# A change to a kernel

A Trainium2 kernel in raw Bass. Each change is traced through the code before it is run; then its result is given, and at the end why.

## The inputs

From the reference program:

~~~python
kernel_name = 'mk_gnn_resnorm_d2_gnn_r8_069c86'
~~~

The reference program's inputs, by name, type and shape:

~~~text
x: float32 [1250, 512]
src: int32 [21250]
dst: int32 [21250]
L0_gnn_W: float32 [512, 512]
L0_gnn_a: float32 [1024, 1]
L0_gnn_base_w: float32 [512, 512]
L0_gnn_spline_w: float32 [512, 512, 8]
L1_gnn_W1: float32 [512, 512]
L1_gnn_b1: float32 [512]
L1_gnn_W2: float32 [512, 512]
L1_gnn_b2: float32 [512]
L1_gnn_gamma: float32 [512]
L1_gnn_beta: float32 [512]
~~~

## The kernel

This version passes the check below. Parts that the changes do not touch are left out, as marked.

~~~python
import concourse.bass as bass
from concourse import mybir
from contextlib import ExitStack
F32 = mybir.dt.float32
R32 = mybir.dt.float32r
F16 = mybir.dt.float16
U16 = mybir.dt.uint16
I32 = mybir.dt.int32
ALU = mybir.AluOpType
ACT = mybir.ActivationFunctionType
AX = mybir.AxisListType
N = 1250
F = 512
P = 125
J = N // P
FT = F // 128
E = 21250
KC = E // P
CPB = KC // J
SLACK = 2
NB = 6
CH = 3
W = 418
NP = CH * W
EROWS = 85
EH = KC // EROWS
NS = 8
GRID_STEP = 2.0 / 5
GRID_0 = -3 * GRID_STEP - 1.0
SLOPE = 0.2
ABSENT = 1e30
EPS = 1e-5
HALF = J // 2
HW = HALF * P
STEPS = FT * (NS + 1)
IOTA = N + 2 * P
def at_least(eng, sem, value):
    if isinstance(value, int) and value <= 0:
        return
    eng.wait_ge(sem, value)
class CountingSemaphores:
    def __init__(self, sem, kind):
        self.onehot_ready = sem(kind + "_onehot_ready")
        self.chunks_summed = sem(kind + "_chunks_summed")
        self.block_taken = sem(kind + "_block_taken")
        self.turned = sem(kind + "_turned")
        self.turn_taken = sem(kind + "_turn_taken")
        self.masked = sem(kind + "_masked")
        self.max_ready = sem(kind + "_max_ready")
def pipeline(steps, *parts):
    for slot in range(-max(lead for lead, _ in parts), steps):
        for lead, part in parts:
            if 0 <= slot + lead < steps:
                part(slot + lead)
def gnn_kernel(nc, x, src, dst, W0, a0, base_w, spline_w, W1, b1, W2, b2, gamma, beta, out):
    ctx = ExitStack()
    with ctx:
        def keep(name, shape, dt):
            return ctx.enter_context(nc.sbuf_tensor(name, shape, dt))
        def region(name, size, *lives):
            made = []
            for life in lives:
                with ExitStack() as stack:
                    made += [stack.enter_context(nc.sbuf_tensor(*t)) for t in life]
            keep(name, [128, size // 4], F32)
            return made
        def sem(name):
            return ctx.enter_context(nc.semaphore(name))
        x_f = keep("x_f", [P, J, F], F32)
        crc = keep("crc", [P, J, NP], U16)
        ident = keep("ident", [128, 128], F32)
        ones = keep("ones", [128, 128], F32)
        ones_r = keep("ones_r", [128, 128], R32)
        ec = keep("ec", [P, 2, KC + 4], F32)
        st = keep("st", [P, 2, J], F32)
        wa = keep("wa", [128, 2, FT], F32)
# ... lines 77 to 85 left out
        stats = keep("stats", [P, J, 6], F32)
        mv = keep("mv", [P, J, 2], F32)
        rstd = keep("rstd", [P, J], F32)
        bstats = keep("bstats", [128, FT, CH, 6], F32)
        bmv = keep("bmv", [128, FT, 2], F32)
        bsc = keep("bsc", [128, FT, 2], F32)
        (oh_src, oh_dst, stage, iota, w_st,
         raw0, base0, raw1, base1, w1h, w1l, w2h, w2l) = region(
            "place_1", 36864,
            [("oh_src", [P, NB, NP], F16), ("oh_dst", [P, NB, 2 * P], F16), ("stage", [P, NP], F32),
             ("iota", [P, IOTA], F16), ("w_st", [128, FT, F], F32)],
            [("raw0", [128, FT, 1024], F32), ("base0", [128, FT, 128], F32),
             ("raw1", [128, FT, 1024], F32), ("base1", [128, FT, 128], F32)],
            [("w1h", [128, FT, F], R32), ("w1l", [128, FT, F], R32),
             ("w2h", [128, FT, F], R32), ("w2l", [128, FT, F], R32)])
        (dgn, ct, vb, ab, bb, sb_, w12, a1) = region(
            "place_2", 25088,
            [("dgn", [P, 2, J, P], F32)],
            [("ct", [P, J, NP], U16)],
            [("vb", [128, 2, HW], F32), ("ab", [128, 3, HW], F32), ("bb", [128, 2, HW], F32),
             ("sb_", [128, 3, HW], F32)],
            [("w12", [128, 2, FT, F], F32), ("a1", [128, FT, W], F32)])
        (pen, tm, t_b, wk, ph, pl, wh, wl, bh, bl, a1h, a1l, ch, ch2, cl) = region(
            "place_3", 20096,
# ... lines 110 to 115 left out
        (s_b, zm_b, m_b, u_b, cb, hh, hl) = region(
            "place_4", 15072,
            [("s_b", [P, NP], F32), ("zm_b", [P, NP], F32), ("m_b", [P, NP], F32)],
            [("u_b", [128, 2, HW], F32), ("cb", [128, 3, HW], F32)],
            [("hh", [128, FT, W], R32), ("hl", [128, FT, W], R32)])
        (xh, xl, raw2, base2, raw3, base3, x1h, x1l) = region(
            "place_5", 40960,
            [("xh", [P, J, F], R32), ("xl", [P, J, F], R32)],
            [("raw2", [128, FT, 1024], F32), ("base2", [128, FT, 128], F32),
             ("raw3", [128, FT, 1024], F32), ("base3", [128, FT, 128], F32)],
            [("x1h", [P, J, F], R32), ("x1l", [P, J, F], R32)])
        (e_i, e_f, a_row, dga, junk, lob, hib, viol, agg, zt) = region(
            "place_6", 20096,
            [("e_i", [EROWS, 2, EH * P], I32), ("e_f", [EROWS, 2, EH * P], F32),
             ("a_row", [1, 2 * F], F32), ("dga", [128, 2, FT, 128], F32), ("junk", [128, 2, F], F32),
             ("lob", [P, KC + 18], F32), ("hib", [P, KC + 18], F32), ("viol", [P, KC + 2], F32)],
            [("agg", [128, FT, NP], F32)],
            [("zt", [128, FT, NP], F32)])
        raws = [raw0, raw1, raw2, raw3]
        bases = [base0, base1, base2, base3]
        ps = ctx.enter_context(nc.psum_tensor("ps", [128, 8, 512], F32))
        edges_in = sem("edges_in"); x_in = sem("x_in"); w_in = sem("w_in"); a_in = sem("a_in")
        cols_in = sem("cols_in"); raw_in = [sem(f"raw{i}_in") for i in range(FT)]; w12_in = sem("w12_in")
        consts = sem("consts"); consts_v = sem("consts_v"); edges_f = sem("edges_f"); edges_t = sem("edges_t")
        edges_ready = sem("edges_ready")
        a_wide = sem("a_wide"); wa_ready = sem("wa_ready"); dga_ready = sem("dga_ready")
        wa_wide = sem("wa_wide"); st_ready = sem("st_ready"); dgn_ready = sem("dgn_ready")
        st_wide = sem("st_wide"); st_rows = sem("st_rows"); viol_step = sem("viol_step")
        viol_sum = sem("viol_sum"); flag_ready = sem("flag_ready")
        x_hi_ready = sem("x_hi_ready"); x_lo_ready = sem("x_lo_ready")
        fast, slow = CountingSemaphores(sem, "fast"), CountingSemaphores(sem, "slow")
        mx_ready = sem("mx_ready"); zm_step = sem("zm_step"); zm_wide = sem("zm_wide")
        zm_row = sem("zm_row"); m_row = sem("m_row"); diag_added = sem("diag_added")
        low = sem("low"); leaky = sem("leaky"); shifted = sem("shifted"); exped = sem("exped")
        p_ready = sem("p_ready"); p_hi = sem("p_hi"); p_lo = sem("p_lo"); p_used = sem("p_used")
        den_step = sem("den_step"); rden_ready = sem("rden_ready"); den_sum = sem("den_sum"); agg_ready = sem("agg_ready")
# ... lines 152 to 164 left out
        PSW = [(3 * par, 3 * par + 3) for par in range(2)]
        def wide(par):
            return ps[0:P, PSW[par][0]:PSW[par][1], 0:W]
        def rows(t):
            return t.rearrange("p (c w) -> p c w", w=W)
        ROUNDS = ((0, 4), (4, 8), (8, J))
        def turn_block(pe, sems, b, r0, apart=1):
            at_least(pe, sems.block_taken, b + 1)
            for r, (lo, hi) in enumerate(ROUNDS):
                bank = 6 + (r0 + r) % 2
                at_least(pe, sems.turn_taken, 3 * b + r - apart)
                for n, rt in enumerate(range(lo, hi)):
                    last = pe.transpose(ps[0:P, bank, n * P:(n + 1) * P], stage[:, rt * P:(rt + 1) * P],
                                        ident[0:P, 0:P])
                last.then_inc(sems.turned, 1)
        def take_block(act, sems, b, summed, par):
            at_least(act, sems.chunks_summed, summed)
            at_least(act, sems.turned, 3 * b)
            act.activation(rows(stage[:, :]), wide(par), ACT.Copy)
            act.activation(ct[:, bass.ds(b, 1), :].rearrange("p o (c w) -> p (o c) w", w=W), wide(par),
                           ACT.Copy).then_inc(sems.block_taken, 1)
        def take_turned(act, sems, b, r0):
            for r, (lo, hi) in enumerate(ROUNDS):
                bank = 6 + (r0 + r) % 2
                at_least(act, sems.turned, 3 * b + r + 1)
                bankv = ps[0:P, bank, 0:(hi - lo) * P].rearrange("p (n c) -> p n c", c=P)
                act.activation(crc[:, lo:hi, bass.ds(b * P, P)], bankv, ACT.Copy)
                if r == 0:
                    at_least(act, sems.masked, b)
                act.activation(pen[:, lo:hi, :], bankv, ACT.Relu, bias=absent[0:P, :],
                               scale=-ABSENT).then_inc(sems.turn_taken, 1)
        def mask_block(pool, sems, b):
            at_least(pool, sems.turn_taken, 3 * (b + 1))
            at_least(pool, sems.max_ready, b)
            trow = t_b[:, bass.ds(b * P, P)].rearrange("p (o c) -> p o c", o=1).broadcast_to([P, J, P])
            pool.tensor_tensor(tm[:, :, :], trow, pen[:, :, :], ALU.subtract).then_inc(sems.masked, 1)
        def max_block(dve, sems, b):
            at_least(dve, sems.masked, b + 1)
            dve.tensor_reduce(mxb[:, :, bass.ds(b, 1)], tm[:, :, :], AX.X, ALU.max).then_inc(sems.max_ready, 1)
        def chunk_free(b, m):
            if m >= NB:
                return CPB * b + m - NB + 3
            if isinstance(b, int) and b == 0:
                return (0, 0, 0, 0, 1, 2)[m]
            before = (12, 13, 14, 15, 16, 11)[m]
            return CPB * (b - 1) + before + 3
        def each_pair(eng, body):
            body(0, True, False)
            with eng.Fori(1, J // 2 - 1) as i:
                body(i, False, False)
            body(J // 2 - 1, False, True)
        FIRST_SLOT = 4
        SUMMED = KC + SLACK
        def widths(c):
            return min(W, N - c * W)
        def chunk(c):
            return slice(c * W, (c + 1) * W)
        def diagonal(dve, diag, col, p, tiles):
            eye = ident[0:p, 0:p].rearrange("p (o c) -> p o c", o=1).broadcast_to([p, tiles, p])
            val = col.rearrange("p (t o) -> p t o", o=1).broadcast_to([p, tiles, p])
            return dve.tensor_tensor(diag, eye, val, ALU.mult)
        def layer_stats(dve, ready, stat, var, h):
            for j in range(h * HALF, (h + 1) * HALF):
                dve.wait_ge(ready, j + 1)
                dve.bn_stats(stats[:, j, :], x_f[:, j, :]).then_inc(stat, 1)
            for j in range(h * HALF, (h + 1) * HALF):
                dve.wait_ge(stat, j + 1)
                dve.bn_aggr(mv[:, j, :], stats[:, j, :]).then_inc(var, 1)
        def layer_std(act, var, std, h):
            act.wait_ge(var, (h + 1) * HALF)
            act.activation(rstd[:, h * HALF:(h + 1) * HALF], mv[:, h * HALF:(h + 1) * HALF, 1], ACT.Sqrt,
                           bias=eps[0:P, :]).then_inc(std, 1)
        def layer_scale(dve, std, step, ready, h):
            half = slice(h * HALF, (h + 1) * HALF)
            dve.wait_ge(std, h + 1)
            dve.reciprocal(rstd[:, half], rstd[:, half]).then_inc(step, 1)
            dve.wait_ge(step, h + 1)
            for j in range(h * HALF, (h + 1) * HALF):
                dve.tensor_scalar(x_f[:, j, :], x_f[:, j, :], mv[:, j, 0:1], rstd[:, j:j + 1],
                                  ALU.subtract, ALU.mult).then_inc(ready, 1)
        def skip_first(part):
            return lambda q: part(q) if q else None
        def spline(q):
            return q - q // (NS + 1) - 1
        def is_silu(q):
            return q % (NS + 1) == 0
        def each_block(eng, body):
            body(0)
            with eng.Fori(1, J) as b:
                body(b)
        block = ctx.enter_context(nc.Block())
        @block.sync
        def _(sp):
            for i, v in enumerate((src, dst)):
                sp.dma_start(e_i[:, i, :], v.rearrange("(q w) -> q w", w=EH * P)).then_inc(edges_in, 16)
            sp.dma_start(a_row[:, :], a0.rearrange("n o -> o n")).then_inc(a_in, 16)
            sp.dma_start(w_st[:, :, :], W0.rearrange("(t p) o -> p t o", p=128)).then_inc(w_in, 16)
            sp.dma_start(x_f[:, :, :], x.rearrange("(j p) f -> p j f", p=P)).then_inc(x_in, 16)
            for i, v in enumerate((b1, b2, gamma, beta)):
                sp.dma_start(cols[:, i, :], v.rearrange("(t p) -> p t", p=128),
                             allow_slow_non_contiguous=True
                             ).then_inc(cols_in, 16)
            sw = spline_w.rearrange("(t p) i c -> p t (i c)", p=128)
            bw = base_w.rearrange("(t p) i -> p t i", p=128)
            def load_raw(it):
                sp.dma_start(raws[it][:, :, :], sw[:, :, it * 1024:(it + 1) * 1024]).then_inc(raw_in[it], 16)
                sp.dma_start(bases[it][:, :, :], bw[:, :, it * 128:(it + 1) * 128]).then_inc(raw_in[it], 16)
            sp.wait_ge(zm_row, 1)
            load_raw(0)
            load_raw(1)
            sp.wait_ge(p_used, CH * J)
            load_raw(2)
            load_raw(3)
            sp.wait_ge(basis_lo, 2 * STEPS)
            for i, v in enumerate((W1, W2)):
                sp.dma_start(w12[:, i, :, :], v.rearrange("(t p) o -> p t o", p=128)).then_inc(w12_in, 16)
            ov = out.rearrange("(j p) f -> p j f", p=P)
            for h in range(2):
                sp.wait_ge(out_ready, (h + 1) * HALF)
                sp.dma_start(ov[:, h * HALF:(h + 1) * HALF, :],
                             x_f[:, h * HALF:(h + 1) * HALF, :]).then_inc(stored, 16)
            sp.wait_ge(stored, 32)
        @block.gpsimd
        def _(pool):
            pool.memset(ident[:, :], 0.0).then_inc(consts, 1)
            pool.memset(ones[:, :], 1.0).then_inc(consts, 1)
            pool.wait_ge(consts, 2)
            pool.affine_select(out=ident[:, :], in_=ident[:, :], compare_op=ALU.not_equal, fill=1.0, base=0,
                               pattern=[[-1, 128]], channel_multiplier=1).then_inc(consts, 1)
            pool.iota(iota[:, :], [[1, IOTA]], base=0, channel_multiplier=0,
                      allow_small_or_imprecise_dtypes=True)
            pool.memset(ec[:, :, KC:], -1.0)
            pool.memset(crc[:, :, N:], 0)
            pool.memset(absent[:, :], ABSENT)
            pool.memset(eps[:, :], EPS)
            pool.memset(s_b[:, N:], 0.0)
            pool.memset(zm_b[:, N:], 0.0)
            pool.memset(lob[:, 0:SLACK], 0.0)
            pool.iota(lob[:, SLACK:SLACK + KC], [[P, J], [0, CPB]], base=0, channel_multiplier=0,
                      allow_small_or_imprecise_dtypes=True)
            pool.iota(hib[:, 0:(J + 1) * CPB], [[P, J + 1], [0, CPB]], base=P, channel_multiplier=0,
                      allow_small_or_imprecise_dtypes=True)
            for c in range(NS):
                last = pool.memset(knot[:, c:c + 1], -float(c + 2))
            last.then_inc(consts, 1)
            pool.wait_ge(x_hi_ready, 1)
            pool.tensor_tensor(xl[:, :, :], x_f[:, :, :], xh[:, :, :].bitcast(F32), ALU.subtract)\
                .then_inc(x_lo_ready, 1)
            pool.wait_ge(st_rows, 2)
            def pair(i, first, last):
                for par in range(2):
                    mask_block(pool, fast, 2 * i + par)
            each_pair(pool, pair)
            pool.wait_ge(flag_ready, 1)
            general = pool.value_load(flag[0:1, 0:1], min_val=0, max_val=1)
            with pool.If(general != 0):
                each_block(pool, lambda b: mask_block(pool, slow, b))
                pool.nop()
            def low_part(q):
                pool.wait_ge(p_hi, q + 1)
                at_least(pool, p_used, q - 1)
                pool.tensor_tensor(pl[:, q % 2, :], wk[:, q % 5, :], ph[:, q % 2, :].bitcast(F32),
                                   ALU.subtract).then_inc(p_lo, 1)
            pipeline(CH * J, (1, low_part))
            def basis_sum(q):
                if not is_silu(q):
                    pool.wait_ge(cubed, spline(q) + 1)
                    pool.tensor_tensor(sb_[:, q % 3, :], sb_[:, q % 3, :], bb[:, spline(q) % 2, :],
                                       ALU.add).then_inc(basis, 1)
            def basis_low(q):
                pool.wait_ge(basis_hi, q + 1)
                at_least(pool, step_used, q - 1)
                pool.tensor_tensor(bl[:, q % 2, :], sb_[:, q % 3, :], bh[:, q % 2, :].bitcast(F32),
                                   ALU.subtract).then_inc(basis_lo, 1)
            pipeline(2 * STEPS, (1, basis_low), (2, basis_sum))
            def hidden_low(c, t):
                pool.wait_ge(a1_hi, c * FT + t + 1)
                at_least(pool, m2_sum, c)
                pool.tensor_tensor(a1l[:, t, :], a1[:, t, :], a1h[:, t, :].bitcast(F32),
                                   ALU.subtract).then_inc(a1_lo, 1)
            for j in range(J):
                pool.wait_ge(x1_hi, j + 1)
                pool.tensor_tensor(x1l[:, j, :], x_f[:, j, :], x1h[:, j, :].bitcast(F32),
                                   ALU.subtract).then_inc(x1_lo, 1)
            for c in range(CH):
                for t in range(FT):
                    hidden_low(c, t)
        @block.scalar
        def _(act):
            act.wait_ge(consts, 4)
            act.activation(ones_r[:, :], ones[:, :], ACT.Copy).then_inc(consts_v, 1)
            act.wait_ge(x_in, 16)
            act.activation(xh[:, :, :], x_f[:, :, :], ACT.Copy).then_inc(x_hi_ready, 1)
            for i, row in enumerate((s_b, t_b)):
                act.wait_ge(st_wide, i + 1)
                for c in range(CH):
                    last = act.activation(row[:, c * W:c * W + widths(c)], ps[0:P, 3 * i + c, 0:widths(c)], ACT.Copy)
                last.then_inc(st_rows, 1)
            def pair(i, first, last):
                for par in range(2):
                    b = 2 * i + par
                    if not (first and par == 0):
                        take_turned(act, fast, b - 1, 1 - par)
                    take_block(act, fast, b, CPB * (b + 1) + SLACK, par)
            each_pair(act, pair)
            take_turned(act, fast, J - 1, 1)
            act.wait_ge(flag_ready, 1)
            general = act.value_load(flag[0:1, 0:1], min_val=0, max_val=1)
            with act.If(general != 0):
                def general_block(b):
                    take_block(act, slow, b, KC * (b + 1), 0)
                    take_turned(act, slow, b, 0)
# ... lines 377 to 382 left out
            def high_part(q):
                act.wait_ge(p_ready, q + 1)
                at_least(act, p_used, q - 1)
                act.activation(ph[:, q % 2, :], wk[:, q % 5, :], ACT.Copy).then_inc(p_hi, 1)
            def exponential(q):
                act.wait_ge(shifted, q + 1)
                act.activation(wk[:, q % 5, :], wk[:, q % 5, :], ACT.Exp).then_inc(exped, 1)
            pipeline(CH * J, (1, high_part), (3, exponential))
            def distance(q):
                if not is_silu(q):
                    n = spline(q)
                    act.wait_ge(u_ready, n // NS + 1)
                    at_least(act, clipped, n - 1)
                    act.activation(vb[:, n % 2, :], u_b[:, n // NS % 2, :], ACT.Abs,
                                   bias=knot[:, n % NS:n % NS + 1]).then_inc(dist, 1)
            def square(q):
                at_least(act, basis_lo, q - 2)
# ... lines 400 to 409 left out
            def weight_high(q):
                act.wait_ge(w_turned, q + 1)
                at_least(act, step_used, q - 1)
                act.activation(wh[:, q % 2, :], ps[:, 5 + q % 2, :], ACT.Copy).then_inc(w_hi, 1)
            def basis_high(q):
                if is_silu(q):
                    act.wait_ge(silu_ready, q // (NS + 1) + 1)
                else:
                    act.wait_ge(basis, spline(q) + 1)
                at_least(act, step_used, q - 1)
                act.activation(bh[:, q % 2, :], sb_[:, q % 3, :], ACT.Copy).then_inc(basis_hi, 1)
            Q = 2 * STEPS
# ... lines 422 to 432 left out
            def count_high(q):
                at_least(act, c_used, q - 1)
                act.activation(ch[:, q % 2, :], crc[:, q % J, chunk(q // J)], ACT.Copy).then_inc(c_hi, 1)
            def h_high(c):
                for t in range(FT):
                    act.wait_ge(c_used, (c + 1) * J)
                    at_least(act, m1_sum, c * FT)
                    act.activation(hh[:, t, :], ps[:, t, 0:W], ACT.Copy).then_inc(h_hi, 1)
            def hidden(c, t):
                act.wait_ge(m1_sum, c * FT + t + 1)
                at_least(act, a1_lo, (c - 1) * FT + t + 1)
                at_least(act, m2_sum, c * FT)
                act.activation(a1[:, t, :], ps[:, 4 + t, 0:W], ACT.Relu, bias=cols[:, 0, t:t + 1]).then_inc(a1_ready, 1)
            def hidden_high(c, t):
                act.wait_ge(a1_ready, c * FT + t + 1)
                act.activation(a1h[:, t, :], a1[:, t, :], ACT.Copy).then_inc(a1_hi, 1)
            def take_z(c):
                for t in range(FT):
                    act.wait_ge(m2_sum, c * FT + t + 1)
                    act.activation(zt[:, t, chunk(c)], ps[:, 4 + t, 0:W], ACT.Identity,
                                   bias=cols[:, 1, t:t + 1]).then_inc(z_ready, 1)
            def wide_counts_high(c):
                with act.If(general != 0):
                    for j in range(J):
                        at_least(act, wide_used, c * J + j)
                        act.activation(ch2[:, :], crc[:, j, chunk(c)], ACT.Copy).then_inc(wide_hi, 1)
                    act.nop()
# ... lines 460 to 497 left out
        def _(dve):
            dve.wait_ge(edges_in, 32)
            dve.tensor_copy(e_f[:, :, :], e_i[:, :, :]).then_inc(edges_f, 1)
            dve.wait_ge(edges_t, 1)
            dve.wait_ge(consts, 4)
            for i in range(2):
                last = dve.tensor_copy(ec[:, i, 0:KC].rearrange("p (q h) -> p h q", h=EH),
                                       ps[0:P, 7, i * KC:(i + 1) * KC].rearrange("p (h q) -> p h q", h=EH))
            last.then_inc(edges_ready, 1)
            dve.wait_ge(edges_ready, 1)
            dve.tensor_tensor(viol[:, 0:KC], ec[:, 1, 0:KC], lob[:, 0:KC], ALU.is_lt).then_inc(viol_step, 1)
            dve.wait_ge(viol_step, 1)
            dve.tensor_tensor(lob[:, 0:KC], ec[:, 1, 0:KC], hib[:, SLACK:SLACK + KC], ALU.is_ge).then_inc(viol_step, 1)
            dve.wait_ge(viol_step, 2)
            dve.tensor_tensor(viol[:, 0:KC], viol[:, 0:KC], lob[:, 0:KC], ALU.add).then_inc(viol_step, 1)
            dve.wait_ge(viol_step, 3)
            dve.tensor_reduce(viol[:, KC:KC + 1], viol[:, 0:KC], AX.X, ALU.max).then_inc(viol_step, 1)
            dve.wait_ge(w_in, 16)
            dve.wait_ge(a_wide, 1)
            for i in range(2):
                for k in range(FT):
                    n = i * FT + k
                    at_least(dve, wa_ready, n - 1)
                    dve.tensor_tensor_reduce(out=junk[:, n % 2, :], in0=w_st[:, k, :], in1=ps[:, i, :],
                                             scale=1.0, scalar=0.0, op0=ALU.mult, op1=ALU.add,
                                             accum_out=wa[:, i, k:k + 1]).then_inc(wa_ready, 1)
            dve.wait_ge(wa_ready, 2 * FT)
            for i in range(2):
                diagonal(dve, dga[:, i, :, :], wa[:, i, :], 128, FT).then_inc(dga_ready, 1)
            dve.wait_ge(viol_sum, 1)
            dve.tensor_scalar(flag[:, :], ps[0:1, 7, 500:501], 1.0, None, ALU.min).then_inc(flag_ready, 1)
            dve.wait_ge(wa_wide, 1)
            dve.wait_ge(x_in, 16)
            for i in range(2):
                for j in range(J):
                    n = i * J + j
                    at_least(dve, st_ready, n - 1)
                    dve.tensor_tensor_reduce(out=junk[0:P, n % 2, :], in0=x_f[:, j, :], in1=ps[0:P, 2 + i, :],
                                             scale=1.0, scalar=0.0, op0=ALU.mult, op1=ALU.add,
                                             accum_out=st[:, i, j:j + 1]).then_inc(st_ready, 1)
            dve.wait_ge(st_ready, 2 * J)
            for i in range(2):
                diagonal(dve, dgn[:, i, :, :], st[:, i, :], P, J).then_inc(dgn_ready, 1)
            def onehot(sems, k, slot, window, width):
                dve.tensor_scalar(oh_src[:, slot, :], iota[:, 0:NP], ec[:, 0, bass.ds(k, 1)], None, ALU.is_equal)
                dve.tensor_scalar(oh_dst[:, slot, 0:width], iota[:, bass.ds(window * P, width)],
                                  ec[:, 1, bass.ds(k, 1)], None, ALU.is_equal).then_inc(sems.onehot_ready, 1)
            for k in range(SLACK):
                onehot(fast, k, FIRST_SLOT + k, 0, P)
            def pair(i, first, last):
                for par in range(2):
                    b = 2 * i + par
                    for m in range(CPB):
                        at_least(dve, fast.chunks_summed, chunk_free(b, m))
                        onehot(fast, CPB * b + m + SLACK, m % NB, b, P if m < CPB - 2 * SLACK else 2 * P)
                        if m == 3 and not first:
                            max_block(dve, fast, b - 2)
            each_pair(dve, pair)
            max_block(dve, fast, J - 2)
            max_block(dve, fast, J - 1)
            general = dve.value_load(flag[0:1, 0:1], min_val=0, max_val=1)
            with dve.If(general != 0):
                dve.wait_ge(fast.chunks_summed, SUMMED)
                def general_block(b):
                    at_least(dve, slow.chunks_summed, KC * b)
                    onehot(slow, 0, 0, b, P)
                    with dve.Fori(1, KC) as k:
                        dve.wait_ge(slow.chunks_summed, KC * b + k)
                        onehot(slow, k, 0, b, P)
                    max_block(dve, slow, b)
                each_block(dve, general_block)
                dve.wait_ge(slow.max_ready, J)
                dve.wait_ge(slow.turn_taken, 3 * J)
                dve.nop()
            dve.wait_ge(fast.max_ready, J)
            dve.wait_ge(fast.turn_taken, 3 * J)
            dve.tensor_reduce(mx[:, :], mxb[:, :, :], AX.X, ALU.max).then_inc(zm_step, 1)
            dve.wait_ge(zm_step, 1)
            dve.tensor_tensor(mx[:, :], mx[:, :], st[:, 0, :], ALU.add).then_inc(zm_step, 1)
            dve.wait_ge(zm_step, 2)
            diagonal(dve, tm[:, :, :], mx[:, :], P, J).then_inc(zm_step, 1)
            for rt in range(J):
                last = dve.tensor_tensor(crc[:, rt, rt * P:(rt + 1) * P], crc[:, rt, rt * P:(rt + 1) * P],
                                         ident[0:P, 0:P], ALU.add)
            last.then_inc(diag_added, 1)
            dve.wait_ge(zm_row, 1)
            dve.scalar_tensor_tensor(m_b[:, :], zm_b[:, :], SLOPE, zm_b[:, :], ALU.mult, ALU.max).then_inc(m_row, 1)
            def lower(q):
                at_least(dve, p_lo, q - 4)
                dve.scalar_tensor_tensor(wk[:, q % 5, :], s_b[:, chunk(q // J)], st[:, 1, q % J:q % J + 1],
                                         zm_b[:, chunk(q // J)], ALU.add, ALU.min).then_inc(low, 1)
            def leak(q):
                dve.wait_ge(low, q + 1)
                dve.scalar_tensor_tensor(wk[:, q % 5, :], wk[:, q % 5, :], SLOPE, wk[:, q % 5, :],
                                         ALU.mult, ALU.max).then_inc(leaky, 1)
            def shift(q):
                dve.wait_ge(leaky, q + 1)
                dve.tensor_tensor(wk[:, q % 5, :], wk[:, q % 5, :], m_b[:, chunk(q // J)],
                                  ALU.subtract).then_inc(shifted, 1)
            def weigh(q):
                dve.wait_ge(exped, q + 1)
                dve.tensor_tensor(wk[:, q % 5, :], wk[:, q % 5, :], ct[:, q % J, chunk(q // J)],
                                  ALU.mult).then_inc(p_ready, 1)
            def position(n):
                at_least(dve, dist, NS * (n - 1))
                g, it = n // FT, n % FT
                dve.tensor_scalar(u_b[:, n % 2, :], agg[:, it, g * HW:(g + 1) * HW], 1.0 / GRID_STEP,
                                  -GRID_0 / GRID_STEP, ALU.mult, ALU.add).then_inc(u_ready, 1)
# ... lines 606 to 621 left out
            def clip(q):
                if not is_silu(q):
                    n = spline(q)
                    dve.wait_ge(dist, n + 1)
                    at_least(dve, cubed, n - 2)
                    dve.tensor_scalar(ab[:, n % 3, :], vb[:, n % 2, :], 2.0, 0.0, ALU.subtract, ALU.min)
                    dve.tensor_scalar(cb[:, n % 3, :], vb[:, n % 2, :], 1.0, 0.0, ALU.subtract, ALU.min)\
                       .then_inc(clipped, 1)
# ... lines 630 to 637 left out
            def weight_low(q):
                dve.wait_ge(w_hi, q + 1)
                dve.tensor_tensor(wl[:, q % 2, :], ps[:, 5 + q % 2, :], wh[:, q % 2, :].bitcast(F32),
                                  ALU.subtract).then_inc(w_lo, 1)
            def add_x(g):
                dve.wait_ge(step_used, (g + 1) * STEPS)
                for n in range(HALF):
                    j = g * HALF + n
                    dve.tensor_tensor(x_f[:, j, :], ps[0:P, n, :], x_f[:, j, :], ALU.add).then_inc(added, 1)
            Q = 2 * STEPS
            weight_low(0)
            def first_half(q):
                if q == STEPS - 1:
                    add_x(0)
                if q == STEPS + 5:
                    layer_stats(dve, added, ln_stat, ln_var, 0)
                if q == STEPS + 12:
                    layer_scale(dve, ln_std, ln_rstd, x1_ready, 0)
# ... lines 656 to 664 left out
            def batch_stats(c):
                for t in range(FT):
                    dve.wait_ge(z_ready, c * FT + t + 1)
                    dve.bn_stats(bstats[:, t, c, :], zt[:, t, c * W:c * W + widths(c)]).then_inc(bn_stat, 1)
# ... lines 669 to 698 left out
            for h in range(2):
                for n in range(HALF):
                    j = h * HALF + n
                    dve.wait_ge(z_turned, j + 1)
                    dve.scalar_tensor_tensor(x_f[:, j, :], x_f[:, j, :], 2.0, ps[0:P, j % 4, :], ALU.mult,
                                             ALU.add).then_inc(out_added, 1)
                layer_stats(dve, out_added, out_stat, out_var, h)
                layer_scale(dve, out_std, out_rstd, out_ready, h)
        @block.tensor
        def _(pe):
            pe.wait_ge(consts, 4)
            pe.wait_ge(edges_f, 1)
            for i in range(2):
                for h in range(EH):
# ... lines 713 to 720 left out
            pe.wait_ge(viol_step, 4)
            pe.wait_ge(edges_ready, 1)
            pe.matmul(ps[0:1, 7, 500:501], viol[:, KC:KC + 1], ones[0:P, 0:1], start=True, stop=True)\
              .then_inc(viol_sum, 1)
            for i in range(2):
                pe.wait_ge(dga_ready, i + 1)
                last = pe.matmul(ps[0:P, 2 + i, :], ones[:, 0:P], dga[:, i, :, :].rearrange("p t c -> p (t c)"),
                                 start=True, stop=True)
            last.then_inc(wa_wide, 1)
            def spread(diag, bank):
                for c in range(CH):
                    last = pe.matmul(ps[0:P, bank + c, 0:widths(c)], ones[0:P, 0:P],
                                     diag[:, c * W:c * W + widths(c)], start=True, stop=True)
                return last
            for i in range(2):
                pe.wait_ge(dgn_ready, i + 1)
                spread(dgn[:, i, :, :].rearrange("p j c -> p (j c)"), 3 * i).then_inc(st_wide, 1)
            def count(slot, off, par, start, stop):
                for c in range(CH):
                    last = pe.matmul(ps[0:P, 3 * par + c, 0:W], oh_dst[:, slot, off:off + P],
                                     oh_src[:, slot, chunk(c)], start=start, stop=stop)
                return last
            pe.wait_ge(st_rows, 2)
            for k in range(SLACK):
                pe.wait_ge(fast.onehot_ready, k + 1)
                count(FIRST_SLOT + k, 0, 0, k == 0, False).then_inc(fast.chunks_summed, 1)
            def pair(i, first, last):
                for par in range(2):
                    b = 2 * i + par
                    for m in range(CPB):
                        pe.wait_ge(fast.onehot_ready, CPB * b + m + SLACK + 1)
                        op = count(m % NB, 0, par, False, m == CPB - 1)
                        if m >= CPB - 2 * SLACK and not (last and par == 1):
                            if m == CPB - 2 * SLACK:
                                at_least(pe, fast.block_taken, b)
                            op = count(m % NB, P, 1 - par, m == CPB - 2 * SLACK, False)
                        op.then_inc(fast.chunks_summed, 1)
                        if m == 5 and not (first and par == 0):
                            turn_block(pe, fast, b - 1, 1 - par)
            each_pair(pe, pair)
            turn_block(pe, fast, J - 1, 1)
            pe.wait_ge(flag_ready, 1)
            general = pe.value_load(flag[0:1, 0:1], min_val=0, max_val=1)
            with pe.If(general != 0):
                pe.wait_ge(fast.block_taken, J)
                pe.wait_ge(fast.turn_taken, 3 * J)
                def general_block(b):
                    at_least(pe, slow.block_taken, b)
                    pe.wait_ge(slow.onehot_ready, KC * b + 1)
                    count(0, 0, 0, True, False).then_inc(slow.chunks_summed, 1)
                    with pe.Fori(1, KC - 1) as k:
                        pe.wait_ge(slow.onehot_ready, KC * b + k + 1)
                        count(0, 0, 0, False, False).then_inc(slow.chunks_summed, 1)
                    pe.wait_ge(slow.onehot_ready, KC * (b + 1))
                    count(0, 0, 0, False, True).then_inc(slow.chunks_summed, 1)
                    turn_block(pe, slow, b, 0, 0)
                each_block(pe, general_block)
                pe.nop()
            pe.wait_ge(zm_step, 3)
            spread(tm[:, :, :].rearrange("p j c -> p (j c)"), 0).then_inc(zm_wide, 1)
            pe.wait_ge(x_lo_ready, 1)
            pe.wait_ge(consts_v, 1)
            pe.wait_ge(zm_row, 1)
            for q in range(CH * J):
                c, j = q // J, q % J
                pe.wait_ge(p_lo, q + 1)
                start, stop = j == 0, j == J - 1
# ... lines 788 to 812 left out
            Q = 2 * STEPS
# ... lines 814 to 867 left out
            def hidden_layer(c):
                layer(c, w1h, w1l, hh, hl, h_lo,
                      lambda t: at_least(pe, z_ready, (c - 1) * FT + t + 1), m1_sum)
            def output_layer(c):
                layer(c, w2h, w2l, a1h, a1l, a1_lo,
                      lambda t: at_least(pe, a1_ready, c * FT + t + 1), m2_sum)
# ... lines 874 to 889 left out
_INS = ["x", "src", "dst", "L0_gnn_W", "L0_gnn_a", "L0_gnn_base_w", "L0_gnn_spline_w", "L1_gnn_W1", "L1_gnn_b1",
        "L1_gnn_W2", "L1_gnn_b2", "L1_gnn_gamma", "L1_gnn_beta"]
def kernel(**inputs):
# ... lines 893 to 898 left out
    for name in _INS:
        a = _np.ascontiguousarray(inputs[name])
        arrays[f"in_{name}"] = a
        args.append(nc.dram_tensor(f"in_{name}", a.shape, _mybir.dt.from_np(a.dtype), kind="ExternalInput").ap())
    args.append(nc.dram_tensor("out_0", (N, F), _mybir.dt.float32, kind="ExternalOutput").ap())
# ... lines 904 to 907 left out
~~~

## The check

Each version is built for the chip and then run in the instruction-level simulator with its race detector on. The run must end, and the outputs must be finite and agree with the reference within bounds. A version can fail by a data race, a semaphore race, a deadlock, NaN or inf, wrong values, a read of memory that it has not written, or a refusal by the build. The simulator fills memory that was never written with NaN and refuses most reads of bytes that still belong to an earlier tile.

## Change 1, to the kernel above

~~~diff
--- before.py
+++ after.py
@@ -67,7 +67,6 @@
         def sem(name):
             return ctx.enter_context(nc.semaphore(name))
         x_f = keep("x_f", [P, J, F], F32)
-        crc = keep("crc", [P, J, NP], U16)
         ident = keep("ident", [128, 128], F32)
         ones = keep("ones", [128, 128], F32)
         ones_r = keep("ones_r", [128, 128], R32)
@@ -89,18 +88,22 @@
         bstats = keep("bstats", [128, FT, CH, 6], F32)
         bmv = keep("bmv", [128, FT, 2], F32)
         bsc = keep("bsc", [128, FT, 2], F32)
-        (oh_src, oh_dst, stage, iota, w_st,
+        (e_i, e_f, a_row, dga, crc) = region(
+            "place_0", 25088,
+            [("e_i", [EROWS, 2, EH * P], I32), ("e_f", [EROWS, 2, EH * P], F32),
+             ("a_row", [1, 2 * F], F32), ("dga", [128, 2, FT, 128], F32)],
+            [("crc", [P, J, NP], U16)])
+        (oh_src, oh_dst, stage, iota, w_st, off,
          raw0, base0, raw1, base1, w1h, w1l, w2h, w2l) = region(
             "place_1", 36864,
             [("oh_src", [P, NB, NP], F16), ("oh_dst", [P, NB, 2 * P], F16), ("stage", [P, NP], F32),
-             ("iota", [P, IOTA], F16), ("w_st", [128, FT, F], F32)],
+             ("iota", [P, IOTA], F16), ("w_st", [128, FT, F], F32), ("off", [P, NP], F16)],
             [("raw0", [128, FT, 1024], F32), ("base0", [128, FT, 128], F32),
              ("raw1", [128, FT, 1024], F32), ("base1", [128, FT, 128], F32)],
             [("w1h", [128, FT, F], R32), ("w1l", [128, FT, F], R32),
              ("w2h", [128, FT, F], R32), ("w2l", [128, FT, F], R32)])
-        (dgn, ct, vb, ab, bb, sb_, w12, a1) = region(
+        (ct, vb, ab, bb, sb_, w12, a1) = region(
             "place_2", 25088,
-            [("dgn", [P, 2, J, P], F32)],
             [("ct", [P, J, NP], U16)],
             [("vb", [128, 2, HW], F32), ("ab", [128, 3, HW], F32), ("bb", [128, 2, HW], F32),
              ("sb_", [128, 3, HW], F32)],
@@ -124,10 +127,9 @@
             [("raw2", [128, FT, 1024], F32), ("base2", [128, FT, 128], F32),
              ("raw3", [128, FT, 1024], F32), ("base3", [128, FT, 128], F32)],
             [("x1h", [P, J, F], R32), ("x1l", [P, J, F], R32)])
-        (e_i, e_f, a_row, dga, junk, lob, hib, viol, agg, zt) = region(
+        (junk, wab, dgn, lob, hib, viol, agg, zt) = region(
             "place_6", 20096,
-            [("e_i", [EROWS, 2, EH * P], I32), ("e_f", [EROWS, 2, EH * P], F32),
-             ("a_row", [1, 2 * F], F32), ("dga", [128, 2, FT, 128], F32), ("junk", [128, 2, F], F32),
+            [("junk", [128, 2, F], F32), ("wab", [P, 2, F], F32), ("dgn", [P, J, P], F32),
              ("lob", [P, KC + 18], F32), ("hib", [P, KC + 18], F32), ("viol", [P, KC + 2], F32)],
             [("agg", [128, FT, NP], F32)],
             [("zt", [128, FT, NP], F32)])
@@ -140,9 +142,10 @@
         edges_ready = sem("edges_ready")
         a_wide = sem("a_wide"); wa_ready = sem("wa_ready"); dga_ready = sem("dga_ready")
         wa_wide = sem("wa_wide"); st_ready = sem("st_ready"); dgn_ready = sem("dgn_ready")
+        row_taken = sem("row_taken"); wab_ready = sem("wab_ready"); product = sem("product"); onehot_act = sem("onehot_act"); off_ready = sem("off_ready")
         st_wide = sem("st_wide"); st_rows = sem("st_rows"); viol_step = sem("viol_step")
         viol_sum = sem("viol_sum"); flag_ready = sem("flag_ready")
-        x_hi_ready = sem("x_hi_ready"); x_lo_ready = sem("x_lo_ready")
+        crc_padded = sem("crc_padded"); x_hi_ready = sem("x_hi_ready"); x_lo_ready = sem("x_lo_ready")
         fast, slow = CountingSemaphores(sem, "fast"), CountingSemaphores(sem, "slow")
         mx_ready = sem("mx_ready"); zm_step = sem("zm_step"); zm_wide = sem("zm_wide")
         zm_row = sem("zm_row"); m_row = sem("m_row"); diag_added = sem("diag_added")
@@ -184,6 +187,8 @@
             act.activation(ct[:, bass.ds(b, 1), :].rearrange("p o (c w) -> p (o c) w", w=W), wide(par),
                            ACT.Copy).then_inc(sems.block_taken, 1)
         def take_turned(act, sems, b, r0):
+            if isinstance(b, int) and b == 0:
+                act.wait_ge(crc_padded, 1)
             for r, (lo, hi) in enumerate(ROUNDS):
                 bank = 6 + (r0 + r) % 2
                 at_least(act, sems.turned, 3 * b + r + 1)
@@ -196,8 +201,10 @@
         def mask_block(pool, sems, b):
             at_least(pool, sems.turn_taken, 3 * (b + 1))
             at_least(pool, sems.max_ready, b)
+            mask_block_on(pool, b).then_inc(sems.masked, 1)
+        def mask_block_on(eng, b):
             trow = t_b[:, bass.ds(b * P, P)].rearrange("p (o c) -> p o c", o=1).broadcast_to([P, J, P])
-            pool.tensor_tensor(tm[:, :, :], trow, pen[:, :, :], ALU.subtract).then_inc(sems.masked, 1)
+            return eng.tensor_tensor(tm[:, :, :], trow, pen[:, :, :], ALU.subtract)
         def max_block(dve, sems, b):
             at_least(dve, sems.masked, b + 1)
             dve.tensor_reduce(mxb[:, :, bass.ds(b, 1)], tm[:, :, :], AX.X, ALU.max).then_inc(sems.max_ready, 1)
@@ -213,6 +220,7 @@
             with eng.Fori(1, J // 2 - 1) as i:
                 body(i, False, False)
             body(J // 2 - 1, False, True)
+        SHARED = (7, 15)
         FIRST_SLOT = 4
         SUMMED = KC + SLACK
         def widths(c):
@@ -294,7 +302,6 @@
             pool.iota(iota[:, :], [[1, IOTA]], base=0, channel_multiplier=0,
                       allow_small_or_imprecise_dtypes=True)
             pool.memset(ec[:, :, KC:], -1.0)
-            pool.memset(crc[:, :, N:], 0)
             pool.memset(absent[:, :], ABSENT)
             pool.memset(eps[:, :], EPS)
             pool.memset(s_b[:, N:], 0.0)
@@ -307,13 +314,28 @@
             for c in range(NS):
                 last = pool.memset(knot[:, c:c + 1], -float(c + 2))
             last.then_inc(consts, 1)
-            pool.wait_ge(x_hi_ready, 1)
-            pool.tensor_tensor(xl[:, :, :], x_f[:, :, :], xh[:, :, :].bitcast(F32), ALU.subtract)\
-                .then_inc(x_lo_ready, 1)
-            pool.wait_ge(st_rows, 2)
+            def products(n0, n1):
+                for n in range(n0, n1):
+                    i, j = (1, n) if n < J else (0, n - J)
+                    at_least(pool, st_ready, n - 1)
+                    pool.tensor_tensor(junk[0:P, n % 2, :], x_f[:, j, :], wab[:, i, :], ALU.mult)\
+                        .then_inc(product, 1)
+            pool.wait_ge(wab_ready, 1)
+            products(0, J)
+            pool.wait_ge(edges_f, 1)
+            pool.wait_ge(wa_wide, 1)
+            pool.memset(crc[:, :, N:], 0).then_inc(crc_padded, 1)
+            pool.wait_ge(st_rows, 1)
             def pair(i, first, last):
                 for par in range(2):
-                    mask_block(pool, fast, 2 * i + par)
+                    b = 2 * i + par
+                    if not (last and par == 1):
+                        mask_block(pool, fast, b)
+                    if first:
+                        products(J + par * HALF, J + (par + 1) * HALF)
+                    pool.wait_ge(x_hi_ready, b + 1)
+                    pool.tensor_tensor(xl[:, bass.ds(b, 1), :], x_f[:, bass.ds(b, 1), :],
+                                       xh[:, bass.ds(b, 1), :].bitcast(F32), ALU.subtract).then_inc(x_lo_ready, 1)
             each_pair(pool, pair)
             pool.wait_ge(flag_ready, 1)
             general = pool.value_load(flag[0:1, 0:1], min_val=0, max_val=1)
@@ -353,19 +375,48 @@
         def _(act):
             act.wait_ge(consts, 4)
             act.activation(ones_r[:, :], ones[:, :], ACT.Copy).then_inc(consts_v, 1)
-            act.wait_ge(x_in, 16)
-            act.activation(xh[:, :, :], x_f[:, :, :], ACT.Copy).then_inc(x_hi_ready, 1)
-            for i, row in enumerate((s_b, t_b)):
-                act.wait_ge(st_wide, i + 1)
-                for c in range(CH):
-                    last = act.activation(row[:, c * W:c * W + widths(c)], ps[0:P, 3 * i + c, 0:widths(c)], ACT.Copy)
-                last.then_inc(st_rows, 1)
+            act.wait_ge(wa_wide, 1)
+            act.activation(wab[:, :, :], ps[0:P, 2:4, :], ACT.Copy).then_inc(wab_ready, 1)
+            def sums(n0, n1):
+                for n in range(n0, n1):
+                    i, j = (1, n) if n < J else (0, n - J)
+                    act.wait_ge(product, n + 1)
+                    act.activation(junk[0:P, n % 2, :], junk[0:P, n % 2, :], ACT.Copy,
+                                   accum_out=st[:, i, j:j + 1]).then_inc(st_ready, 1)
+            def take_row(i, row):
+                for r, (lo, hi) in enumerate(ROUNDS):
+                    act.wait_ge(st_wide, 3 * i + r + 1)
+                    act.activation(row[:, lo * P:hi * P], ps[0:P, 6 + r % 2, 0:(hi - lo) * P], ACT.Copy)\
+                       .then_inc(row_taken, 1)
+                act.nop().then_inc(st_rows, 1)
+            def onehot_src(b, m):
+                k = CPB * b + m + SLACK
+                act.wait_ge(fast.chunks_summed, chunk_free(b, m))
+                act.activation(off[:, :], iota[:, 0:NP], ACT.Abs, bias=ec[:, 0, bass.ds(k, 1)], scale=-1.0)\
+                   .then_inc(off_ready, 1)
+                act.wait_ge(off_ready, 2 * (b - 2) + (m == SHARED[1]) + 1)
+                act.activation(oh_src[:, m % NB, :], off[:, :], ACT.Relu, bias=ones[0:P, 0:1], scale=-1.0)\
+                   .then_inc(onehot_act, 1)
+            sums(0, J)
             def pair(i, first, last):
                 for par in range(2):
                     b = 2 * i + par
+                    if first and par == 1:
+                        take_row(0, t_b)
+                    if not first:
+                        onehot_src(b, SHARED[0])
                     if not (first and par == 0):
                         take_turned(act, fast, b - 1, 1 - par)
+                    if not first:
+                        onehot_src(b, SHARED[1])
+                    if last and par == 0:
+                        take_row(1, s_b)
+                    act.wait_ge(x_in, 16)
+                    act.activation(xh[:, bass.ds(b, 1), :], x_f[:, bass.ds(b, 1), :], ACT.Copy)\
+                       .then_inc(x_hi_ready, 1)
                     take_block(act, fast, b, CPB * (b + 1) + SLACK, par)
+                    if first:
+                        sums(J + par * HALF, J + (par + 1) * HALF)
             each_pair(act, pair)
             take_turned(act, fast, J - 1, 1)
             act.wait_ge(flag_ready, 1)
@@ -526,20 +577,10 @@
                 diagonal(dve, dga[:, i, :, :], wa[:, i, :], 128, FT).then_inc(dga_ready, 1)
             dve.wait_ge(viol_sum, 1)
             dve.tensor_scalar(flag[:, :], ps[0:1, 7, 500:501], 1.0, None, ALU.min).then_inc(flag_ready, 1)
-            dve.wait_ge(wa_wide, 1)
-            dve.wait_ge(x_in, 16)
-            for i in range(2):
-                for j in range(J):
-                    n = i * J + j
-                    at_least(dve, st_ready, n - 1)
-                    dve.tensor_tensor_reduce(out=junk[0:P, n % 2, :], in0=x_f[:, j, :], in1=ps[0:P, 2 + i, :],
-                                             scale=1.0, scalar=0.0, op0=ALU.mult, op1=ALU.add,
-                                             accum_out=st[:, i, j:j + 1]).then_inc(st_ready, 1)
-            dve.wait_ge(st_ready, 2 * J)
-            for i in range(2):
-                diagonal(dve, dgn[:, i, :, :], st[:, i, :], P, J).then_inc(dgn_ready, 1)
-            def onehot(sems, k, slot, window, width):
-                dve.tensor_scalar(oh_src[:, slot, :], iota[:, 0:NP], ec[:, 0, bass.ds(k, 1)], None, ALU.is_equal)
+            def onehot(sems, k, slot, window, width, shared=False):
+                if not shared:
+                    dve.tensor_scalar(oh_src[:, slot, :], iota[:, 0:NP], ec[:, 0, bass.ds(k, 1)], None,
+                                      ALU.is_equal)
                 dve.tensor_scalar(oh_dst[:, slot, 0:width], iota[:, bass.ds(window * P, width)],
                                   ec[:, 1, bass.ds(k, 1)], None, ALU.is_equal).then_inc(sems.onehot_ready, 1)
             for k in range(SLACK):
@@ -549,11 +590,22 @@
                     b = 2 * i + par
                     for m in range(CPB):
                         at_least(dve, fast.chunks_summed, chunk_free(b, m))
-                        onehot(fast, CPB * b + m + SLACK, m % NB, b, P if m < CPB - 2 * SLACK else 2 * P)
+                        onehot(fast, CPB * b + m + SLACK, m % NB, b, P if m < CPB - 2 * SLACK else 2 * P,
+                               not first and m in SHARED)
+                        if first and par == 1 and m == 6:
+                            dve.wait_ge(st_ready, J)
+                            diagonal(dve, dgn[:, :, :], st[:, 1, :], P, J).then_inc(dgn_ready, 1)
+                        if last and par == 0 and m == 6:
+                            dve.wait_ge(st_ready, 2 * J)
+                            dve.wait_ge(st_wide, len(ROUNDS))
+                            diagonal(dve, dgn[:, :, :], st[:, 0, :], P, J).then_inc(dgn_ready, 1)
                         if m == 3 and not first:
                             max_block(dve, fast, b - 2)
             each_pair(dve, pair)
             max_block(dve, fast, J - 2)
+            dve.wait_ge(fast.turn_taken, 3 * J)
+            dve.wait_ge(fast.max_ready, J - 1)
+            mask_block_on(dve, J - 1).then_inc(fast.masked, 1)
             max_block(dve, fast, J - 1)
             general = dve.value_load(flag[0:1, 0:1], min_val=0, max_val=1)
             with dve.If(general != 0):
@@ -732,15 +784,22 @@
                     last = pe.matmul(ps[0:P, bank + c, 0:widths(c)], ones[0:P, 0:P],
                                      diag[:, c * W:c * W + widths(c)], start=True, stop=True)
                 return last
-            for i in range(2):
+            def spread_row(i):
                 pe.wait_ge(dgn_ready, i + 1)
-                spread(dgn[:, i, :, :].rearrange("p j c -> p (j c)"), 3 * i).then_inc(st_wide, 1)
+                for r, (lo, hi) in enumerate(ROUNDS):
+                    if i:
+                        pe.wait_ge(fast.turn_taken, 3 * (J - 2))
+                    at_least(pe, row_taken, 3 * i + r - 1)
+                    pe.matmul(ps[0:P, 6 + r % 2, 0:(hi - lo) * P], ones[0:P, 0:P],
+                              dgn[:, lo:hi, :].rearrange("p j c -> p (j c)"), start=True, stop=True)\
+                      .then_inc(st_wide, 1)
             def count(slot, off, par, start, stop):
                 for c in range(CH):
                     last = pe.matmul(ps[0:P, 3 * par + c, 0:W], oh_dst[:, slot, off:off + P],
                                      oh_src[:, slot, chunk(c)], start=start, stop=stop)
                 return last
-            pe.wait_ge(st_rows, 2)
+            pe.wait_ge(edges_ready, 1)
+            pe.wait_ge(wab_ready, 1)
             for k in range(SLACK):
                 pe.wait_ge(fast.onehot_ready, k + 1)
                 count(FIRST_SLOT + k, 0, 0, k == 0, False).then_inc(fast.chunks_summed, 1)
@@ -749,14 +808,23 @@
                     b = 2 * i + par
                     for m in range(CPB):
                         pe.wait_ge(fast.onehot_ready, CPB * b + m + SLACK + 1)
+                        if not first and m in SHARED:
+                            pe.wait_ge(onehot_act, 2 * (b - 2) + (m == SHARED[1]) + 1)
                         op = count(m % NB, 0, par, False, m == CPB - 1)
                         if m >= CPB - 2 * SLACK and not (last and par == 1):
                             if m == CPB - 2 * SLACK:
                                 at_least(pe, fast.block_taken, b)
                             op = count(m % NB, P, 1 - par, m == CPB - 2 * SLACK, False)
                         op.then_inc(fast.chunks_summed, 1)
-                        if m == 5 and not (first and par == 0):
+                        if first and par == 1 and m == 7:
+                            spread_row(0)
+                            pe.wait_ge(row_taken, 3)
+                            pe.wait_ge(flag_ready, 1)
+                        if m == (8 if first else 5) and not (first and par == 0):
                             turn_block(pe, fast, b - 1, 1 - par)
+                        if last and par == 0 and m == 9:
+                            spread_row(1)
+                            pe.wait_ge(row_taken, 6)
             each_pair(pe, pair)
             turn_block(pe, fast, J - 1, 1)
             pe.wait_ge(flag_ready, 1)
@@ -778,7 +846,7 @@
                 pe.nop()
             pe.wait_ge(zm_step, 3)
             spread(tm[:, :, :].rearrange("p j c -> p (j c)"), 0).then_inc(zm_wide, 1)
-            pe.wait_ge(x_lo_ready, 1)
+            pe.wait_ge(x_lo_ready, J)
             pe.wait_ge(consts_v, 1)
             pe.wait_ge(zm_row, 1)
             for q in range(CH * J):
~~~

### Trace

1. Hunks in order.
- `crc` leaves its own allocation and joins `place_0`, shared with `e_i`, `e_f`, `a_row`, `dga`.
- `off` joins `place_1`. `dgn` moves from `place_2` to `place_6` and halves. `wab` is new in `place_6`.
- New semaphores: `row_taken`, `wab_ready`, `product`, `onehot_act`, `off_ready`, `crc_padded`.
- `take_turned` waits `crc_padded` for block 0. `mask_block` is split. `SHARED = (7, 15)` is new.
- GpSimd: `products`, a delayed `crc` memset, one `st_rows` wait instead of two, and `xl` in ten slices.
- ScalarE: `wab` copy, `sums`, `take_row`, `onehot_src`, and `xh` in slices.
- VectorE: the dot products are removed together with `wait_ge(wa_wide, 1)` and `wait_ge(x_in, 16)`. `dgn` is built inside the chunk loop, and the last mask moves here.
- TensorE: `spread_row` into banks 6 and 7 inside the loop, extra waits, and `x_lo_ready` to J.

2. Space. `place_0`: `crc` is 10·1254·2 = 25080 bytes, within 25088. The older life is 2000 + 2000 + 4096 + 4096 = 12192. `place_1`, each tensor rounded up to 32 bytes: 15072 + 3008 + 5024 + 3008 + 8192 + 2528 = 36832, within 36864. `place_6`: 4096 + 4096 + 5000 + 752 + 752 + 688 = 15384, within 20096. All three fit.

3. Does `crc` overwrite live bytes of `place_0`? The memset follows `pool.wait_ge(edges_f, 1)`, so `e_i` has been read. It also follows `pool.wait_ge(wa_wide, 1)`, whose increment sits on the last matmul reading `dga`. The Trainium skill says matmuls complete in program order, so earlier TensorE reads of `e_f` and `a_row` are finished too. ScalarE writes `crc` first in `take_turned` for block 0, behind `act.wait_ge(crc_padded, 1)`. This place is ordered.

4. `wab`: `act.activation(wab[:, :, :], ps[0:P, 2:4, :], ACT.Copy)` follows `act.wait_ge(wa_wide, 1)`. ScalarE may read PSUM. GpSimd then reads `wab` from SBUF, which is legal, after `pool.wait_ge(wab_ready, 1)`. TensorE starts counting, which uses banks 0 to 5, after `pe.wait_ge(wab_ready, 1)`, so banks 2 and 3 have been drained.

5. Who orders the other operand of `products`, namely `x_f[:, j, :]`? The writer is `sp.dma_start(x_f[:, :, :], ...)`, incrementing `x_in` by 16. The GpSimd stream up to `products(0, J)` waits `consts` 2, then `wab_ready` 1, and nothing on `x_in`.

Can `wab_ready` carry it? ScalarE waits `consts` 4 and `wa_wide` 1 before that copy. `wa_wide` comes from TensorE after `dga_ready`, which VectorE raises after `edges_in`, `w_in` and `a_wide`. The old VectorE wait on `x_in` is removed, and it stood later than `dga_ready` anyway. The ScalarE wait on `x_in` now stands inside `pair`, after `sums(0, J)`, and `sums(0, J)` itself needs `product`. It therefore comes after the GpSimd reads and cannot order them.

6. Could queue order serve? `w_st` is loaded before `x_f` on the same queue, so `w_in` at 16 says nothing about the later transfer. The Trainium skill's DMA page says that the ordering available is the completion semaphore at its full count. TensorE lines 713 to 720 are left out; their content is not guessed at. On the printed lines, the first trip n = 0 reads `x_f[:, 0, :]` with no edge from the DMA that writes it. All ten of the first products share this. That is an unordered write and read of SBUF. If the transfer is late, the read meets unwritten bytes as well.

7. Progress through the first pair. ScalarE, block 0: `xh` slice 0, then `take_block`, then `if first: sums(J + par * HALF, ...)`, so n runs 10 to 14 and begins with `act.wait_ge(product, 11)`. GpSimd has raised `product` to 10 in `products(0, J)`. Its next ones are inside its own `pair`, behind `pool.wait_ge(st_rows, 1)` and `mask_block(pool, fast, 0)`.

Who raises `st_rows`? `take_row(0, t_b)`, on ScalarE at block 1, after the blocked `sums`. `turn_taken` 3, which `mask_block` needs, likewise comes from `take_turned` at block 1.

8. Is there another path for that `product`? Every increment is in `products`, called in just these places. HALF is 5 and J is 10, so `products(10, 15)` is the only source of the eleventh. ScalarE waits for GpSimd, and GpSimd waits for a later ScalarE instruction. The cycle exists on every schedule that gets this far.

9. Does TensorE stop before that point? ScalarE's `take_block` for block 0 needs `chunks_summed` 19. Those chunks need only one-hots made by VectorE, since `first` keeps `SHARED` off. VectorE's `st_ready` wait for J falls in block 1 at m = 6, and `sums(0, J)` supplies it. So the run does arrive at the cycle, but only after the ten early products.

10. Remaining places, briefly. `onehot_src` computes Relu(1 − |iota − src|), which is exactly 1 or 0 for integers; it waits for `off_ready` between its two instructions. `spread_row` stays within a bank: at most four tiles, 500 columns. Banks 6 and 7 are handed back by `row_taken`. The `flag` read of bank 7 precedes `turn_block` through `pe.wait_ge(flag_ready, 1)`, although `spread_row(0)` itself writes column range 0 to 499 of bank 7 earlier. It waits `dgn_ready`, which VectorE raises after the `flag` instruction in its queue.

11. Weighing. Two faults stand in the printed lines. The GpSimd read of `x_f` without `x_in` is met first: it happens before any block is counted, and no edge orders it on any schedule. The circular wait between `sums(10, 15)` and `st_rows` follows later, and would end the run if the earlier access were not reported. The forecast is a data race on `x_f`, with a deadlock as the next candidate.

Verdict before the run: it fails with a data race (chance of passing: 2 in 100).

### Result

The version failed with a data race.

~~~text
RaceCondition: Single-core race (core 0)
READ(x_f) without proper synchronization with prior op WRITE(x_f) that updates x_in to 16, but this READ only waited on x_in >= 0. The prior op is SDMA packets on HWDGE queue of SP (qSPDynamicHW) engines 0,1,2,3,4 (#4 on engine 0).
Prior Instruction I-56 :  SP DMACopy out=[dt.float32@x_f_set:[[5120, 125], [512, 10], [1, 512]]] in=[dt.float32@in_x_set:[[512, 125], [64000, 10], [1, 512]]] queue=qSPDynamicHW mode=Copy oob_is_err=True cce_op=AluOpType.bypass single_packet=False ant_dge_precooked=True  update:S[x_in]+=16
Current Instruction I-105 :  PL TensorTensor wait:S[wab_ready]>=1 out=[dt.float32@junk_set:[[1024, 125], [1, 512]]] in=[dt.float32@x_f_set:[[5120, 125], [1, 512]], dt.float32@wab_set+512:[[1024, 125], [1, 512]]] op=AluOpType.mult  update:S[product]++1
~~~

## Trying a fix

Step 5 found it: I-105 is trip n = 0, waiting only on wab_ready while I-56 writes x_f and raises x_in to 16. One GpSimd wait covers every product. Steps 7 and 8's deadlock is mended too, as is the nop's early st_rows.

~~~diff
--- before.py
+++ after.py
@@ -321,4 +321,5 @@
                     pool.tensor_tensor(junk[0:P, n % 2, :], x_f[:, j, :], wab[:, i, :], ALU.mult)\
                         .then_inc(product, 1)
+            pool.wait_ge(x_in, 16)
             pool.wait_ge(wab_ready, 1)
             products(0, J)
@@ -326,12 +327,13 @@
             pool.wait_ge(wa_wide, 1)
             pool.memset(crc[:, :, N:], 0).then_inc(crc_padded, 1)
+            products(J, J + HALF)
             pool.wait_ge(st_rows, 1)
             def pair(i, first, last):
                 for par in range(2):
                     b = 2 * i + par
+                    if first and par == 1:
+                        products(J + HALF, 2 * J)
                     if not (last and par == 1):
                         mask_block(pool, fast, b)
-                    if first:
-                        products(J + par * HALF, J + (par + 1) * HALF)
                     pool.wait_ge(x_hi_ready, b + 1)
                     pool.tensor_tensor(xl[:, bass.ds(b, 1), :], x_f[:, bass.ds(b, 1), :],
@@ -389,4 +391,5 @@
                     act.activation(row[:, lo * P:hi * P], ps[0:P, 6 + r % 2, 0:(hi - lo) * P], ACT.Copy)\
                        .then_inc(row_taken, 1)
+                act.wait_ge(row_taken, 3 * (i + 1))
                 act.nop().then_inc(st_rows, 1)
             def onehot_src(b, m):
~~~

The x_in wait orders every product after the load. Products 10 to 14 now precede st_rows, and 15 to 19 precede the second mask, which needs turn_taken 6 from block 2, so sums can finish in both first blocks. The row_taken wait completes each row before st_rows rises. No space changes. The remaining risk lies in code not yet reached, such as banks 6 and 7, the shared one-hots and left-out lines. Chance of passing: 77 in 100.

The patched version passed the check.

The pass confirms the three hunks together; none was run alone, and the patched version was not run on a chip. The patch cures the race, and its reordering removes the circular wait. The `row_taken` wait rests on the Trainium skill's PSUM page, by which a nop's increment is no completion signal; no message pointed at it.

## Why change 1 failed

In the passing kernel VectorE's own `dve.wait_ge(x_in, 16)` guarded the dot products. GpSimd's first read of `x_f` was guarded by `x_hi_ready`, raised after ScalarE's `act.wait_ge(x_in, 16)`. Change 1 deletes the VectorE wait and lets `products` on GpSimd read `x_f` behind `wab_ready` alone, while ScalarE's wait on `x_in` now comes after `sums(0, J)`.

A chip is exposed too. The rule is the Trainium skill's DMA page: only the full completion count shows that the data has landed, and the completion of an earlier transfer on the queue, such as that of `w_st`, does not show that `x_f` has landed. Stale `x_f` values would give wrong sums; how often was not run.

The trace in hindsight. The forecast was right. Step 5 decided it, with step 6 closing queue order as an escape.

Step 1's "one `st_rows` wait instead of two" is false: GpSimd had one such wait before and after, its value lowered from 2 to 1.

The cycle of steps 7 to 9 holds in the code. The race stopped the first run, so the deadlock itself was not run. The patched version lacks it: products 10 to 14 precede the `st_rows` wait, and 15 to 19 precede the second mask.

Step 3's claim about TensorE reads of `e_f` and `a_row` leans on left-out lines. The recounted totals 12192, 36832 and 15384 hold. The trace did not take up `act.nop().then_inc(st_rows, 1)`, which the try guarded.

To carry over. When work moves to another engine and its old block is deleted, list each wait deleted with it and find, for every operand loaded by DMA, a wait on that load's semaphore that reaches the new reader before its first read.
